# A change to a kernel

A Trainium2 kernel in raw Bass. Each change is traced through the code before it is run; then its result is given, and at the end why.

## The inputs

The reference program's inputs, by name, type and shape:

~~~text
x: float32 [6250, 256]
src: int32 [200000]
dst: int32 [200000]
L0_gnn_W: float32 [512, 256]
L0_gnn_b: float32 [256]
L0_mix_Wqkv: float32 [256, 768]
L0_mix_Wout: float32 [256, 256]
L0_mix_gamma: float32 [256]
L0_ffn_router_w: float32 [8, 256]
L0_ffn_w1: float32 [8, 256, 256]
L0_ffn_b1: float32 [8, 256]
L0_ffn_w2: float32 [8, 256, 256]
L0_ffn_b2: float32 [8, 256]
~~~

## The kernel

This version passes the check below. Parts that the changes do not touch are left out, as marked.

~~~python
from collections import namedtuple
from contextlib import ExitStack
import concourse.bass as bass
from concourse import mybir
F32 = mybir.dt.float32
F16 = mybir.dt.float16
I32 = mybir.dt.int32
U32 = mybir.dt.uint32
ALU = mybir.AluOpType
ACT = mybir.ActivationFunctionType
AX = mybir.AxisListType
P = 128
NODES = 6250
EDGES = 200000
D = 256
KC = D // P
HEADS = 8
DH = D // HEADS
EXPERTS = 8
LN_EPS = 1e-5
NORM_FLOOR = 1e-12
SCALE = DH ** -0.5
RSQRT_MAGIC = 0x5F3759DF
RSQRT_UNSCALE = -1.0 / 8192
BLOCKS = -(-NODES // P)
LAST_ROWS = NODES - (BLOCKS - 1) * P
NODES_PAD = BLOCKS * P
EDGES_PER_NODE = EDGES // NODES
TILES = BLOCKS * P * EDGES_PER_NODE // P
EDGE_TILES = -(-EDGES // P)
TILE_NODES = P // EDGES_PER_NODE
SETS = 12
GROUP_TILES, GROUP_SPAN = 2, 11
SET_GROUPS = P // GROUP_SPAN
SET_TILES = SET_GROUPS * GROUP_TILES
SET_ROWS = SET_GROUPS * GROUP_SPAN
DENSE_TILES = SETS * SET_TILES
GROUPS_IN_ALL = SETS * SET_GROUPS
KEYS = BLOCKS * GROUP_SPAN
KEY_COLS = KEYS + KEYS % 2
HALF_HI = (range(0, BLOCKS // 2), range(BLOCKS // 2, BLOCKS))
HALF_KEYS = [slice(h.start * GROUP_SPAN, h.stop * GROUP_SPAN) for h in HALF_HI]
BUILD_BUFS = 3
DOH_RING = 8
DOH_BATCH = 4
MULT_CHUNK = 7
GATHER_TILES = EDGE_TILES - DENSE_TILES
ZONE_TILES = 16
ZONES = -(-GATHER_TILES // ZONE_TILES)
ZONE_NODES = ZONE_TILES * TILE_NODES
ZONE_BACK = (P - ZONE_NODES) // 2
SET_NODES = SET_TILES * TILE_NODES
SET_BACK = (P - SET_NODES) // 2
FAR_ZONES = TILES // ZONE_TILES
SUM_COLS = NODES_PAD + P
CHUNK = 7
CHUNKS = BLOCKS // CHUNK
GROUP_CHUNKS = (range(0, 1), range(1, 3), range(3, 5), range(5, 7))
GROUPS = len(GROUP_CHUNKS)
GROUP_MOST = 2 * CHUNK
PIECES = (range(0, 7), range(7, 21), range(21, 35), range(35, 42), range(42, 49))
PIECES_OF = ((0,), (1,), (2,), (3, 4))
RING = 24
OH_RING = 16
OH_BATCH = 4
GATHERS_PER_WAIT = 8
LEAD = 8
HI_ON_VECTOR = 3
FULL_TILES, LAST_EDGES = divmod(EDGES, P)
REACH, GROUP_REACH = (P - 1) / 2, (GROUP_SPAN - 1) / 2
KV_BUFS = 4
LAG = 2
assert BLOCKS == CHUNK * CHUNKS and DENSE_TILES % DOH_BATCH == 0 and DENSE_TILES % DOH_RING == 0
C_EYE = P
C_IOTA = 384
C_MASK = 512
C_COLS = 640
WEIGHT_LOADS = 10
Q_LINKS, SPLIT_LINKS = 3, 1
HEAD_LINKS = 32
ROUTE_LINKS, PICK_LINKS = 9, 7
B1_TILES, B2_TILES = 4, 3
B1_DENSE, B2_DENSE = 2.1, 2.7
BUILD_COST, HI_COST, FINISH_COST = 0.46, 0.23, 0.6
HEAD0_TILES = (4, 4, 8)
MAIN_RATE = 2.6
EARLY_EXPERTS = 6
# ... lines 88 to 91 left out
def zone_start(z):
    return TILE_NODES * (DENSE_TILES + z * ZONE_TILES) - ZONE_BACK
def set_start(s):
    return s * SET_NODES - SET_BACK
def sum_col(node):
    return node + ZONE_BACK
def zone_ends(tiles):
    return [j // ZONE_TILES for j in tiles if j % ZONE_TILES == ZONE_TILES - 1 or j == GATHER_TILES - 1]
def dense_pieces():
    pieces = []
    for s in range(SETS):
        for g in range(SET_GROUPS):
            pieces.append((BUILD_COST, Build(s, g)))
            if g == 2 and s:
                pieces.append((FINISH_COST, Finish(s - 1)))
        for h in range(0, BLOCKS, MULT_CHUNK):
            pieces.append((HI_COST * MULT_CHUNK, Mult(s, range(h, h + MULT_CHUNK))))
    return pieces + [(FINISH_COST, Finish(SETS - 1))]
def plan_b():
    units, pieces, given, spent, tile = [], dense_pieces(), 0.0, 0.0, 0
    for kind, tiles, budget in (("b1", B1_TILES, B1_DENSE), ("b2", B2_TILES, B2_DENSE)):
        for k in range(BLOCKS):
            given += budget
            now = []
            while pieces and spent < given:
                spent += pieces[0][0]
                now.append(pieces.pop(0)[1])
            half = len(now) // 2
            units.append(Unit(kind, k, range(tile, tile + tiles), now[:half], now[half:]))
            tile += tiles
    assert not pieces
    return units, tile
UNITS, B_TILES = plan_b()
B1_UNITS, B2_UNITS = UNITS[:BLOCKS], UNITS[BLOCKS:]
HEAD0_PARTS = [range(B_TILES + sum(HEAD0_TILES[:n]), B_TILES + sum(HEAD0_TILES[:n + 1])) for n in range(3)]
MAIN_TILE = HEAD0_PARTS[-1].stop
MAIN_ZONE = -(-B_TILES // ZONE_TILES) if B_TILES % ZONE_TILES else B_TILES // ZONE_TILES
def main_steps():
    count = [0, 0] + [min(GATHER_TILES - MAIN_TILE, int(MAIN_RATE * k)) for k in range(BLOCKS * EXPERTS - LAG + 1)]
    return [(*divmod(k, EXPERTS), range(MAIN_TILE + count[k], MAIN_TILE + count[k + 1]))
            for k in range(BLOCKS * EXPERTS)]
STEPS = main_steps()
assert STEPS[-1][2].stop == GATHER_TILES
def dense_uses(pieces):
    return [("set", p.set) for p in pieces if isinstance(p, Finish)]
def use_order():
    order = ["base", "place", "flag"]
    for u in B1_UNITS:
        order += [("xn", u.block), *dense_uses(u.before), *dense_uses(u.after)]
        order += [("zone", z) for z in zone_ends(u.tiles)]
    order += ["k_col", "k_row"]
    for u in B2_UNITS:
        order += [*dense_uses(u.before), *dense_uses(u.after)] + [("zone", z) for z in zone_ends(u.tiles)]
    order += [("zone", z) for z in zone_ends(HEAD0_PARTS[0])] + [("q", 0), "context"]
    order += [("zone", z) for part in HEAD0_PARTS[1:] for z in zone_ends(part)] + [("tokens", 0)]
    for m, e, tiles in STEPS:
        if e == 0:
            order.append(("logits", m))
        if e == 1 and m + 1 < BLOCKS:
            order.append(("q", m + 1))
        if e == 2:
            order.append(("combine", m))
        if e == 3:
            order.append(("bias", m))
        order += [("zone", z) for z in zone_ends(tiles)]
        if e == EXPERTS - 1 and m + 1 < BLOCKS:
            order.append(("tokens", m + 1))
    return order
USE = {name: n for n, name in enumerate(use_order())}
HALF_OF = {(s, g, h): (s * SET_GROUPS + g) * 2 + h for s in range(SETS) for g in range(SET_GROUPS) for h in (0, 1)}
def windows_of(b):
    zones = [z for z in range(ZONES) if -P < zone_start(z) - b * P < P]
    sets = [s for s in range(SETS) if -P < set_start(s) - b * P < P]
    return sets, zones
def stand_alone(engine, passed):
    engine.sem_inc(passed, 1)
def gps_kernel(nc, x, src, dst, gnn_w, gnn_b, wqkv, wout, gamma, router_wt, w1, b1t, w2, b2, consts, out):
    with ExitStack() as ctx:
        def sb(name, cols, dt=F32, rows=P):
            return ctx.enter_context(nc.sbuf_tensor("sb_" + name, [rows, cols], dt))
        def bank(name):
            return ctx.enter_context(nc.psum_tensor("ps_" + name, [P, 512], F32))
        def sem(name):
            return ctx.enter_context(nc.semaphore(name))
        table = nc.dram_tensor("xn_table", [NODES_PAD, 2 * D], F16, kind="Internal").ap()
        xnt_dram = nc.dram_tensor("xn_transposed", [BLOCKS * P, D], F32, kind="Internal").ap()
        kv_dram = nc.dram_tensor("keys_values", [NODES_PAD, 2 * D], F32, kind="Internal").ap()
# ... lines 179 to 250 left out
        WE = EXPERTS * KC * D
        w1_sb = arena[:, 0:WE].rearrange("p (e k h) -> p e k h", e=EXPERTS, k=KC)
        w2_sb = arena[:, WE:2 * WE].rearrange("p (e k h) -> p e k h", e=EXPERTS, k=KC)
        def buf(tensor, n, first=0):
            return tensor[:, first + n * D:first + (n + 1) * D]
        def halves(ap):
            return ap.rearrange("p (k c) -> p k c", k=KC)
        def by_head(ap):
            return ap.rearrange("p (h c) -> p h c", h=HEADS)
# ... lines 260 to 287 left out
        PLACE_SLOT = RING - 6
# ... lines 289 to 325 left out
        tile_i = small_i[:, 0:GROUP_MOST]
        top_i = small_i[:, 8:16].bitcast(U32)
        top_ib = small_i[:, 16:24].bitcast(U32)
        const_landed, dst_landed, idx_landed = sem("const_landed"), sem("dst_landed"), sem("idx_landed")
        x_landed = [sem(f"x_landed{c}") for c in range(CHUNKS)]
        weights_landed = sem("weights_landed")
        experts_landed = [sem(f"expert_landed{e}") for e in range(EXPERTS)]
        passed = sem("passed")
        base_made, sums_cleared = sem("base_made"), sem("sums_cleared")
        cleared = sem("cleared")
        place_row_made = sem("place_row_made")
        stats_made = sem("stats_made")
        stat_chain, rstd_made = sem("stat_chain"), sem("rstd_made")
        xn_made, hi_made, lo_made = sem("xn_made"), sem("hi_made"), sem("lo_made")
        rows_stored = sem("rows_stored")
        far_chain, far_reduced, flag_made = sem("far_chain"), sem("far_reduced"), sem("flag_made")
        edge_chain, dist_made, rel_made = sem("edge_chain"), sem("dist_made"), sem("rel_made")
        landed = [sem(f"gather_landed{r}") for r in range(RING)]
        tiles_used = sem("tiles_used")
        onehot_made = sem("onehot_made")
        dense_onehots = sem("dense_onehots")
        half_built, half_evicted = sem("half_built"), sem("half_evicted")
        set_summed, set_copied, set_added = sem("set_summed"), sem("set_copied"), sem("set_added")
        placed = sem("placed")
        zone_copied = sem("zone_copied")
        zone_added = sem("zone_added")
        turn_filled, turn_read = sem("turn_filled"), sem("turn_read")
        pre_idx, pre_landed = sem("pre_idx"), sem("pre_landed")
        pre_chain, pre_onehots, pre_summed = sem("pre_chain"), sem("pre_onehots"), sem("pre_summed")
        pre_copied, pre_turned, pre_added = sem("pre_copied"), sem("pre_turned"), sem("pre_added")
        xb_landed = [sem("xb_landed0"), sem("xb_landed1")]
        xn_copied = sem("xn_copied")
        kv_filled = sem("kv_filled")
        kv_copied = sem("kv_copied")
        xnt_stored = [sem("xnt_stored0"), sem("xnt_stored1")]
        kv_stored = [sem("kv_stored0"), sem("kv_stored1")]
        k_maxed = sem("k_maxed")
# ... lines 363 to 380 left out
        def wait(engine, semaphore, value):
            if value > 0:
                engine.wait_ge(semaphore, value)
        def rows_of(b):
            return LAST_ROWS if b == BLOCKS - 1 else P
        def zone_bank(z):
            return zone_sum[0] if z < MAIN_ZONE else zone_sum[(z - MAIN_ZONE + 1) % 2]
        @block.sync
        def _(sp):
# ... lines 390 to 417 left out
            def load_xb(b):
                sp.dma_start(x_b[b % 2], x[b * P:(b + 1) * P, :]).then_inc(xb_landed[b % 2], 16)
# ... lines 420 to 433 left out
            def load_kv(b):
                n, rows = b % KV_BUFS, rows_of(b)
                keys = kv_dram[b * P:b * P + rows, 0:D]
                values = kv_dram[b * P:b * P + rows, D:2 * D].rearrange("p (k c) -> p k c", k=KC)
                sp.dma_start(k_b[n][0:rows], keys).then_inc(k_landed[n], 16)
                sp.dma_start(v_b[n][0:rows, :, 0:P], values).then_inc(k_landed[n], 16)
            def load_block(b):
                sp.dma_start(xnt[b % 2], xnt_dram[b * P:(b + 1) * P, :]).then_inc(xnt_landed[b % 2], 16)
                sp.dma_start(x_in[b % 2], x[b * P:(b + 1) * P, :]).then_inc(xin_landed[b % 2], 16)
            last_finish = max(u.block for u in B2_UNITS if Finish(SETS - 1) in u.before + u.after)
            def load_expert(e):
                sp.dma_start(w1_sb[:, e, :, :], w1[e].rearrange("(k p) h -> p k h", p=P)).then_inc(experts_landed[e], 16)
                sp.dma_start(w2_sb[:, e, :, :], w2[e].rearrange("(k p) h -> p k h", p=P)).then_inc(experts_landed[e], 16)
# ... lines 447 to 472 left out
        def _(pool):
            ends = P * SET_TILES
            pool.iota(rel_wide[:, 0:DENSE_TILES].bitcast(I32), [[SET_NODES, SETS], [0, SET_TILES]],
                      base=set_start(0), channel_multiplier=0)
            full = (TILES - DENSE_TILES) // ZONE_TILES
            done = DENSE_TILES + full * ZONE_TILES
            pool.iota(rel_wide[:, DENSE_TILES:done].bitcast(I32), [[ZONE_NODES, full], [0, ZONE_TILES]],
                      base=zone_start(0), channel_multiplier=0)
            if done < TILES:
                pool.iota(rel_wide[:, done:TILES].bitcast(I32), [[0, TILES - done]], base=zone_start(full),
                          channel_multiplier=0)
            pool.iota(key_number.bitcast(I32), [[1, KEY_COLS]], base=0, channel_multiplier=0).then_inc(base_made, 1)
            pool.iota(row_number.bitcast(I32), [[1, GROUP_SPAN]], base=0, channel_multiplier=0).then_inc(place_row_made, 1)
            pool.wait_ge(place_row_made, 1)
            pool.tensor_copy(row_float, row_number.bitcast(I32)).then_inc(place_row_made, 1)
            pool.wait_ge(place_row_made, 2)
            pool.wait_ge(far_chain, 1)
            pool.tensor_tensor(
                place_row.rearrange("p (g c) -> p g c", c=GROUP_SPAN),
                rel_wide[0:1, 0:DENSE_TILES:GROUP_TILES].unsqueeze(2).to_broadcast([1, GROUPS_IN_ALL, GROUP_SPAN]),
                row_float.unsqueeze(1).to_broadcast([1, GROUPS_IN_ALL, GROUP_SPAN]),
                ALU.add).then_inc(place_row_made, 1)
            pool.wait_ge(idx_landed, 16)
            pool.wait_ge(cleared, 1)
            pool.wait_ge(rows_stored, 16 * len(PIECES))
            def gather(tile_idx, place, signal):
                pool.indirect_dma_start(ring3[:, place, 0:2 * D], None, table,
                                        bass.IndirectOffsetOnAxis(tile_idx, 0)).then_inc(signal, 16)
            pool.wait_ge(flag_made, 1)
            some_far = pool.value_load(flag[0:1, 0:1], min_val=0, max_val=P * NODES_PAD)
            with pool.If(some_far > 0):
                with pool.Fori(0, FAR_ZONES) as z:
                    pool.wait_ge(pre_summed, z * BLOCKS + 1)
                    pool.tensor_copy(idx_now[:, :],
                                     idx[:, bass.ds(z * ZONE_TILES, ZONE_TILES)]).then_inc(pre_idx, 1)
                    pool.wait_ge(pre_idx, z + 1)
                    stand_alone(pool, passed)
                    for j in range(ZONE_TILES):
                        gather(idx_now[:, j:j + 1], j, pre_landed)
                pool.wait_ge(pre_summed, FAR_ZONES * BLOCKS + 1)
            for j in range(GATHER_TILES):
                if j % GATHERS_PER_WAIT == 0:
                    pool.wait_ge(tiles_used, j + GATHERS_PER_WAIT)
                    stand_alone(pool, passed)
                if j == PLACE_SLOT:
                    pool.wait_ge(cleared, 2)
                gather(idx[:, DENSE_TILES + j:DENSE_TILES + j + 1], j % RING, landed[j % RING])
        @block.tensor
        def _(pe):
            pe.sem_inc(tiles_used, RING)
            pe.sem_inc(expert_filled, len(act_h))
            pe.sem_inc(pre_summed, 1)
            def sum_tiles(tiles):
                for j in tiles:
                    z, place = divmod(j, ZONE_TILES)
                    first, last = place == 0, j in (z * ZONE_TILES + ZONE_TILES - 1, GATHER_TILES - 1)
                    oh, rows = onehot3[:, j % OH_RING, :], ring3[:, j % RING, :]
                    if first:
                        if z == MAIN_ZONE:
                            pe.wait_ge(set_copied, SETS)
                        wait(pe, zone_copied, z if z < MAIN_ZONE else z - 1)
                    pe.wait_ge(landed[j % RING], (j // RING + 1) * 16)
                    pe.wait_ge(onehot_made, j // OH_BATCH + 1)
                    pe.matmul(zone_bank(z)[:, 0:D], oh, rows[:, 0:D], start=first, stop=False, skip_group_check=True)
                    pe.matmul(zone_bank(z)[:, 0:D + 1], oh, rows[:, D:2 * D + 1], start=False, stop=last,
                              skip_group_check=True).then_inc(tiles_used, 1)
            def turn(use, ins):
                pe.wait_ge(turn_read, USE[use])
                for k in range(KC):
                    t = pe.transpose(turned[:, k * P:(k + 1) * P], ins[:, k * P:(k + 1) * P], eye)
                return t
            def turn_zones(tiles):
                for z in zone_ends(tiles):
                    pe.wait_ge(zone_copied, z + 1)
                    turn(("zone", z), zone_sb[z % 2]).then_inc(turn_filled, 1)
            def dense(pieces):
                for p in pieces:
                    if isinstance(p, Build):
                        build_group(p.set * SET_GROUPS + p.group)
                    elif isinstance(p, Mult):
                        multiply(p.set, p.chunk)
                    else:
                        place_set(p.set)
            def build_group(g):
                pe.wait_ge(dense_onehots, g * GROUP_TILES // DOH_BATCH + 1)
                for h in (0, 1):
                    q = g * 2 + h
                    wait(pe, half_evicted, q - BUILD_BUFS + 1)
                    keys = HALF_KEYS[h]
                    for n in range(GROUP_TILES):
                        place = (g * GROUP_TILES + n) % DOH_RING
                        mm = pe.matmul(build[q % BUILD_BUFS][:, 0:keys.stop - keys.start], lo_onehot3[:, place, :],
                                       key_onehot3[:, place, keys], start=n == 0, stop=n == GROUP_TILES - 1,
                                       skip_group_check=True)
                    mm.then_inc(half_built, 1)
            def multiply(s, chunk):
                first_half = chunk.stop <= HALF_HI[0].stop
                pe.wait_ge(half_evicted, (s + 1) * SET_GROUPS * 2 - first_half)
                wait(pe, set_copied, s)
                for h in chunk:
                    pe.matmul(set_sum[0:SET_ROWS, 0:D], adj3[:, h, :], rows16[:, h, 0:D], start=h == 0, stop=False,
                              skip_group_check=True)
                    mm = pe.matmul(set_sum[0:SET_ROWS, 0:D + 1], adj3[:, h, :], rows16[:, h, D:2 * D + 1],
                                   start=False, stop=h == BLOCKS - 1, skip_group_check=True)
                if chunk.stop == BLOCKS:
                    mm.then_inc(set_summed, 1)
            def place_set(s):
                pe.wait_ge(set_copied, s + 1)
                pe.wait_ge(placed, s + 1)
                pe.wait_ge(turn_read, USE["set", s])
                to = place_onehot[s % 2][0:SET_ROWS, :]
                for k in range(KC):
                    pe.matmul(turned[:, k * P:(k + 1) * P], set_sb[0:SET_ROWS, k * P:(k + 1) * P], to,
                              start=True, stop=True, skip_group_check=True)
                pe.matmul(turned[:, D:D + 1], to, set_sb[0:SET_ROWS, D:D + 1], start=True, stop=True,
                          skip_group_check=True).then_inc(turn_filled, 1)
            pe.wait_ge(far_chain, 1)
            pe.matmul(turned[:, 0:GROUPS_IN_ALL], ones[0:1, :], rel_wide[0:1, 0:DENSE_TILES:GROUP_TILES],
                      start=True, stop=True, skip_group_check=True).then_inc(turn_filled, 1)
            pe.wait_ge(place_row_made, 3)
            pe.wait_ge(turn_read, USE["place"])
            for s in range(SETS):
                mm = pe.matmul(turned[0:SET_ROWS, 2 * P + s:2 * P + s + 1],
                               place_row[:, s * SET_ROWS:(s + 1) * SET_ROWS], ones[0:1, 0:1],
                               start=True, stop=True, skip_group_check=True)
            mm.then_inc(turn_filled, 1)
            pe.wait_ge(far_reduced, 1)
            pe.wait_ge(turn_read, USE["flag"])
            pe.matmul(turned[0:1, 0:1], far_max, ones[:, 0:1], start=True, stop=True).then_inc(turn_filled, 1)
            pe.wait_ge(flag_made, 1)
            some_far = pe.value_load(flag[0:1, 0:1], min_val=0, max_val=P * NODES_PAD)
            with pe.If(some_far > 0):
                with pe.Fori(0, FAR_ZONES) as z:
                    pe.wait_ge(pre_landed, (z + 1) * (16 * ZONE_TILES))
                    stand_alone(pe, passed)
                    with pe.Fori(0, BLOCKS) as w:
                        n = z * BLOCKS + w
                        pe.wait_ge(pre_onehots, n + 1)
                        for j in range(ZONE_TILES):
# ... lines 612 to 614 left out
                            mm = pe.matmul(zone_sum[0][:, 0:D + 1], oh, rows[:, D:2 * D + 1], start=False,
                                           stop=j == ZONE_TILES - 1, skip_group_check=True)
                        mm.then_inc(pre_summed, 1)
                        pe.wait_ge(pre_copied, n + 1)
                        pe.wait_ge(pre_added, n + 1)
# ... lines 620 to 624 left out
            def keys_values(b):
                pe.wait_ge(turn_read, USE["xn", b] + 1)
                wait(pe, kv_copied, b - 1)
                for c in range(KC):
                    mm = pe.matmul(kv_bank[b % 2][:, :], halves(xnt_b[b % 2])[:, c, :], w_kv3[:, c, :],
                                   start=c == 0, stop=c == KC - 1)
                mm.then_inc(kv_filled, 1)
            for u in B1_UNITS:
                pe.wait_ge(xn_copied, u.block + 1)
# ... lines 634 to 646 left out
            def add_context(b):
                n, rows = b % KV_BUFS, rows_of(b)
                pe.wait_ge(k_exped, b + 1)
                for c in range(KC):
                    mm = pe.matmul(context[c], k_b[n][0:rows, c * P:(c + 1) * P], v_b[n][0:rows, c, :],
                                   start=False, stop=b == BLOCKS - 1, skip_group_check=True)
                mm.then_inc(context_summed, 1)
            for u in B2_UNITS:
                dense(u.before)
# ... lines 656 to 659 left out
            def project(b):
                pe.wait_ge(xnt_landed[b % 2], b // 2 * 16 + 16)
                wait(pe, proj_read, 2 * b)
                for c in range(KC):
                    mm = pe.matmul(proj[:, :], halves(xnt[b % 2])[:, c, :], w_aq3[:, c, :],
                                   start=c == 0, stop=c == KC - 1)
                mm.then_inc(proj_filled, 1)
            def turn_q(b):
                pe.wait_ge(q_ready, b + 1)
# ... lines 669 to 676 left out
                for n, (start, degrees) in enumerate(parts):
                    move = start - b * P
                    mm = pe.matmul(turned[:, D:D + 1], shifted16[:, P - move:2 * P - move], degrees,
                                   start=n == 0, stop=n == len(parts) - 1, skip_group_check=True)
                mm.then_inc(turn_filled, 1)
            def mix(b):
                pe.wait_ge(turn_read, USE["q", b] + 1)
                pe.wait_ge(proj_read, 2 * b + 1)
                for c in range(KC):
                    pe.matmul(proj[:, 0:D], sums3[:, c, sum_col(b * P):sum_col(b * P) + P], w_nb3[:, c, :],
                              start=c == 0, stop=c == KC - 1, skip_group_check=True)
                for c in range(KC):
                    mm = pe.matmul(proj[:, D:2 * D], halves(q_turned[:, 0:D])[:, c, :], w_mix3[:, c, :],
                                   start=c == 0, stop=c == KC - 1, skip_group_check=True)
                mm.then_inc(proj_filled, 1)
            def turn_tokens(b):
                pe.wait_ge(tokens_ready, b + 1)
                turn(("tokens", b), tokens).then_inc(turn_filled, 1)
            def route(b):
                pe.wait_ge(turn_read, USE["logits", b])
                for c in range(KC):
                    mm = pe.matmul(turned[:, 0:EXPERTS], halves(tokens_t[b % 2])[:, c, :], router3[:, c, :],
                                   start=c == 0, stop=c == KC - 1, skip_group_check=True)
                mm.then_inc(turn_filled, 1)
            def turn_combine(b):
                pe.wait_ge(turn_read, USE["combine", b])
                pe.wait_ge(combine_made, b + 1)
                pe.transpose(turned[0:EXPERTS, 0:P], combine[b % 2], eye).then_inc(turn_filled, 1)
            def add_b2(b):
                pe.wait_ge(turn_read, USE["bias", b])
                pe.matmul(turned[:, 0:D], combine_t, b2_row[:, :], start=True, stop=True,
                          skip_group_check=True).then_inc(turn_filled, 1)
            def up(b, e):
                wait(pe, hidden_act, b * EXPERTS + e - 1)
                if b == 0:
                    pe.wait_ge(experts_landed[e], 32)
                for j in range(KC):
                    for c in range(KC):
                        mm = pe.matmul(hidden[e % 2][:, j * P:(j + 1) * P],
                                       w1_sb[:, e, c, j * P:(j + 1) * P], halves(tokens_t[b % 2])[:, c, :],
                                       start=c == 0, stop=c == KC - 1, skip_group_check=True)
                mm.then_inc(hidden_filled, 1)
            def down(n):
                e = n % EXPERTS
                pe.wait_ge(hidden_act, n + 1)
                wait(pe, expert_added, n - 1)
                for c in range(KC):
                    mm = pe.matmul(expert[e % 2][:, 0:D], halves(act_h[e % len(act_h)])[:, c, :], w2_sb[:, e, c, :],
                                   start=c == 0, stop=c == KC - 1, skip_group_check=True)
                mm.then_inc(expert_filled, 1)
            project(0)
            sum_tiles(HEAD0_PARTS[0])
# ... lines 729 to 735 left out
            for c in range(KC):
                mm = pe.matmul(proj[:, c * D:(c + 1) * D], halves(ctx_t)[:, c, :], w_out3[:, c, :],
                               start=True, stop=True, skip_group_check=True)
            mm.then_inc(mix_filled, 1)
            turn_zones(HEAD0_PARTS[1])
            pe.wait_ge(mix_ready, 1)
# ... lines 742 to 771 left out
        def _(act):
            def clear_sums(n):
                act.wait_ge(lo_made, n + 1)
                last = n == len(PIECES) - 1
                cols = sums[:, PIECES[n].start * D:KC * SUM_COLS if last else PIECES[n].stop * D]
                act.activation(cols, zeros[:, 0:1].to_broadcast([P, cols.shape[1]]),
                               ACT.Copy).then_inc(sums_cleared, 1)
            for g in range(GROUPS):
                act.wait_ge(rstd_made, g + 1)
                for n in PIECES_OF[g]:
                    for b in PIECES[n]:
                        xb = xn_all[:, b, :]
                        ins = act.activation(xb, xb, ACT.Identity, bias=shift[:, b:b + 1], scale=rstd[:, b:b + 1])
                    ins.then_inc(xn_made, 1)
                    if n < HI_ON_VECTOR:
                        act.wait_ge(xn_made, n + 1)
                        act.activation(rows16[:, PIECES[n].start:PIECES[n].stop, 0:D],
                                       xn_all[:, PIECES[n].start:PIECES[n].stop, :], ACT.Copy).then_inc(hi_made, 1)
            for n in range(len(PIECES)):
                clear_sums(n)
            act.wait_ge(flag_made, 1)
            some_far = act.value_load(flag[0:1, 0:1], min_val=0, max_val=P * NODES_PAD)
            with act.If(some_far > 0):
                with act.Fori(0, FAR_ZONES * BLOCKS) as n:
                    act.wait_ge(pre_summed, n + 2)
                    act.wait_ge(pre_added, n + 1)
                    act.activation(zone_sb[0][:, :], zone_sum[0][:, 0:D + 1], ACT.Copy).then_inc(pre_copied, 1)
                act.wait_ge(pre_added, FAR_ZONES * BLOCKS + 1)
            def copy_zones(tiles):
                for z in zone_ends(tiles):
                    act.wait_ge(tiles_used, min((z + 1) * ZONE_TILES, GATHER_TILES) + RING)
                    wait(act, zone_added, z - 1)
                    act.activation(zone_sb[z % 2][:, :], zone_bank(z)[:, 0:D + 1], ACT.Copy).then_inc(zone_copied, 1)
            def dense(pieces):
                for p in pieces:
                    if isinstance(p, Build):
                        for h in (0, 1):
                            q = (p.set * SET_GROUPS + p.group) * 2 + h
                            act.wait_ge(half_built, q + 1)
                            to = adj3[:, HALF_HI[h].start:HALF_HI[h].stop,
                                      p.group * GROUP_SPAN:(p.group + 1) * GROUP_SPAN]
                            keys = HALF_KEYS[h].stop - HALF_KEYS[h].start
                            act.activation(to, build[q % BUILD_BUFS][:, 0:keys].rearrange(
                                "p (h c) -> p h c", c=GROUP_SPAN), ACT.Copy).then_inc(half_evicted, 1)
                    elif isinstance(p, Mult) and p.chunk.stop == BLOCKS:
                        act.wait_ge(set_summed, p.set + 1)
                        if p.set:
                            act.wait_ge(turn_filled, USE["set", p.set - 1] + 1)
                        act.activation(set_sb[0:SET_ROWS, :], set_sum[0:SET_ROWS, 0:D + 1],
                                       ACT.Copy).then_inc(set_copied, 1)
            def make_xn(b):
                act.wait_ge(xb_landed[b % 2], b // 2 * 16 + 16)
                act.activation(xn_b, x_b[b % 2], ACT.Identity, bias=shift[:, b:b + 1],
                               scale=rstd[:, b:b + 1]).then_inc(xn_copied, 1)
# ... lines 826 to 840 left out
            def exp_keys(b):
                n, rows = b % KV_BUFS, rows_of(b)
                act.wait_ge(k_shifted, b + 1)
                act.activation(k_b[n][0:rows], k_b[n][0:rows], ACT.Exp).then_inc(k_exped, 1)
            exp_keys(0)
            for u in B2_UNITS:
# ... lines 847 to 851 left out
            def exp_q(b):
                act.wait_ge(proj_read, 2 * b + 1)
                act.activation(q_soft, q_soft, ACT.Exp).then_inc(q_exped, 1)
            def copy_q(b):
                act.wait_ge(turn_filled, USE["q", b] + 1)
                act.activation(q_turned, turned[:, 0:D + 1], ACT.Copy).then_inc(turn_read, 1)
            def copy_tokens(b):
                act.wait_ge(turn_filled, USE["tokens", b] + 1)
                act.activation(tokens_t[b % 2], turned[:, 0:D], ACT.Copy).then_inc(turn_read, 1)
            def gelu(b, e):
                act.wait_ge(hidden_filled, b * EXPERTS + e + 1)
                act.wait_ge(expert_filled, b * EXPERTS + e + 1)
                for j in range(KC):
                    ins = act.activation(halves(act_h[e % len(act_h)])[:, j, :], hidden[e % 2][:, j * P:(j + 1) * P],
                                         ACT.Gelu, bias=b1_col[:, e * KC + j:e * KC + j + 1])
                ins.then_inc(hidden_act, 1)
# ... lines 868 to 892 left out
        def _(dve):
            dve.sem_inc(pre_added, 1)
            class Chain:
                def __init__(self, done, before, links=0):
                    self.done, self.before, self.links = done, before, links
                def link(self, ins, meanwhile=None):
                    self.links += 1
                    ins.then_inc(self.done, 1)
                    if meanwhile:
                        next(meanwhile, None)
                    dve.wait_ge(self.done, self.before + self.links)
            def rsqrt(chain, v, y, h, bits, meanwhile=None):
                chain.link(dve.tensor_scalar(bits, v.bitcast(I32), 1, None, ALU.logical_shift_right), meanwhile)
                chain.link(dve.tensor_scalar(y.bitcast(I32), bits, -1.0, float(RSQRT_MAGIC), ALU.mult, ALU.add),
                           meanwhile)
                for _ in range(3):
                    chain.link(dve.tensor_tensor(h, v, y, ALU.mult), meanwhile)
                    chain.link(dve.scalar_tensor_tensor(out=h, in0=h, scalar=-0.5, in1=y, op0=ALU.mult,
                                                        op1=ALU.mult), meanwhile)
                    chain.link(dve.scalar_tensor_tensor(out=y, in0=h, scalar=1.5, in1=y, op0=ALU.add,
                                                        op1=ALU.mult), meanwhile)
# ... lines 914 to 946 left out
            def take_stats(g):
                blocks = [b for c in GROUP_CHUNKS[g] for b in range(c * CHUNK, (c + 1) * CHUNK)]
                for n, b in enumerate(blocks):
                    if b % CHUNK == 0:
                        dve.wait_ge(x_landed[b // CHUNK], 16)
                    ins = dve.bn_stats(stats[g % 2][:, 6 * n:6 * n + 6], xn_all[:, b, :])
                    if b == blocks[-1]:
                        ins.then_inc(stats_made, 1)
                    yield
            def measure_groups():
                by_group = (P, GROUPS_IN_ALL, GROUP_TILES)
                dve.wait_ge(turn_filled, USE["base"] + 1)
                dve.scalar_tensor_tensor(
                    out=group_rel.rearrange("p (g t) -> p g t", t=GROUP_TILES),
                    in0=rel_wide[:, 0:DENSE_TILES].rearrange("p (g t) -> p g t", t=GROUP_TILES), scalar=-GROUP_REACH,
                    in1=turned[:, 0:GROUPS_IN_ALL].unsqueeze(2).to_broadcast(by_group),
                    op0=ALU.add, op1=ALU.subtract).then_inc(turn_read, 1)
                dve.wait_ge(turn_read, USE["base"] + 1)
                dve.scalar_tensor_tensor(out=group_out, in0=group_rel, scalar=-1.0, in1=group_rel, op0=ALU.mult,
                                         op1=ALU.max).then_inc(dist_made, 1)
# ... lines 967 to 987 left out
            def make_lo(n):
                piece = slice(PIECES[n].start, PIECES[n].stop)
                dve.wait_ge(hi_made, n + 1)
                dve.tensor_tensor(rows16[:, piece, D:2 * D], xn_all[:, piece, :], rows16[:, piece, 0:D],
                                  ALU.subtract).then_inc(lo_made, 1)
# ... lines 993 to 1025 left out
            def make_onehot(place, rel_col):
                return dve.tensor_scalar(onehot3[:, place, :], iota16[:, :], rel_col, None, ALU.is_equal)
            some_far = dve.value_load(flag[0:1, 0:1], min_val=0, max_val=P * NODES_PAD)
            with dve.If(some_far > 0):
                dve.wait_ge(sums_cleared, len(PIECES))
                dve.tensor_scalar(dist, dist, REACH, None, ALU.is_gt).then_inc(far_chain, 1)
                dve.wait_ge(far_chain, 2)
# ... lines 1033 to 1055 left out
            dve.tensor_scalar(rel_pairs, rel_wide.unsqueeze(2).to_broadcast([P, TILES, 2]), REACH, None,
                              ALU.add).then_inc(rel_made, 1)
            dve.wait_ge(turn_filled, USE["place"] + 1)
            dve.memset(ring3[:, PLACE_SLOT:RING, 2 * D:2 * D + 1], 1.0).then_inc(cleared, 1)
            dve.tensor_copy(shifted16[:, :], cst[:, 0:3 * P])
            dve.wait_ge(rel_made, 1)
            def compare(to, numbers, pairs, cols):
                tiles = to.shape[1]
                return dve.tensor_tensor(
                    to.rearrange("p t (c two) -> p t c two", two=2),
                    numbers.rearrange("p (c two) -> p c two", two=2).unsqueeze(1).to_broadcast(
                        [P, tiles, cols // 2, 2]),
                    pairs.unsqueeze(2).to_broadcast([P, tiles, cols // 2, 2]), ALU.is_equal)
            def make_onehots(j):
                if j >= GATHER_TILES:
                    return
                tiles = min(OH_BATCH, GATHER_TILES - j)
                place = j % OH_RING
                dve.wait_ge(tiles_used, j + tiles + RING - OH_RING)
                compare(onehot3[:, place:place + tiles, :], iota16[:, :],
                        rel_pairs[:, DENSE_TILES + j:DENSE_TILES + j + tiles, :], P).then_inc(onehot_made, 1)
            def onehots(tiles):
                for j in tiles:
                    if j % OH_BATCH == 0:
                        make_onehots(j + LEAD)
                        yield
            for j in range(0, LEAD, OH_BATCH):
                make_onehots(j)
            dve.wait_ge(idx_landed, 16)
            dve.tensor_scalar(src_hi.bitcast(I32), idx[:, 0:DENSE_TILES], 7, None, ALU.logical_shift_right)
            dve.tensor_scalar(src_lo.bitcast(I32), idx[:, 0:DENSE_TILES], P - 1, None, ALU.bitwise_and)
            dve.tensor_tensor(group_rel, group_out, group_rel, ALU.add).then_inc(edge_chain, 1)
            dve.wait_ge(edge_chain, 2)
            dve.tensor_copy(lo_pairs3, src_lo.bitcast(I32).unsqueeze(2).to_broadcast([P, DENSE_TILES, 2]))
            dve.scalar_tensor_tensor(out=src_hi, in0=src_hi.bitcast(I32), scalar=float(GROUP_SPAN), in1=group_rel,
                                     op0=ALU.mult, op1=ALU.add).then_inc(edge_chain, 1)
            dve.wait_ge(edge_chain, 3)
# ... lines 1093 to 1095 left out
            def make_dense_onehots(n):
                t = n * DOH_BATCH
                if t >= DENSE_TILES:
                    return
                place = t % DOH_RING
                if t >= DOH_RING:
                    dve.wait_ge(half_built, (t + DOH_BATCH - DOH_RING) // GROUP_TILES * 2)
                compare(lo_onehot3[:, place:place + DOH_BATCH, :], iota16[:, :], lo_pairs3[:, t:t + DOH_BATCH, :], P)
                compare(key_onehot3[:, place:place + DOH_BATCH, :], iota_key[:, :],
                        rel_pairs[:, t:t + DOH_BATCH, :], KEY_COLS).then_inc(dense_onehots, 1)
# ... lines 1106 to 1108 left out
            def dense(pieces):
                for p in pieces:
                    if isinstance(p, Build):
                        t = (p.set * SET_GROUPS + p.group + 1) * GROUP_TILES
                        if t % DOH_BATCH == 0:
                            make_dense_onehots(t // DOH_BATCH - 1 + dense_lead)
                    elif isinstance(p, Mult):
                        if p.chunk.start == 0:
                            if p.set >= 2:
                                dve.wait_ge(turn_filled, USE["set", p.set - 2] + 1)
                            dve.tensor_scalar(place_onehot[p.set % 2][0:SET_ROWS, :], iota_w[0:SET_ROWS],
                                              place_col[0:SET_ROWS, p.set:p.set + 1], None,
                                              ALU.is_equal).then_inc(placed, 1)
                    else:
                        add_set(p.set)
            def add_set(s):
                dve.wait_ge(turn_filled, USE["set", s] + 1)
                wait(dve, set_added, s)
                first = sum_col(set_start(s))
                window = sums3[:, :, first:first + P]
                dve.tensor_copy(set_deg[:, s:s + 1], turned[:, D:D + 1])
                dve.tensor_tensor(window, turned3, window, ALU.add).then_inc(set_added, 1)
                dve.wait_ge(set_added, s + 1)
                stand_alone(dve, turn_read)
            def add_zones(tiles):
                for z in zone_ends(tiles):
                    dve.wait_ge(turn_filled, USE["zone", z] + 1)
                    wait(dve, zone_added, z)
                    first = sum_col(zone_start(z))
                    window = sums3[:, :, first:first + P]
                    dve.tensor_tensor(window, turned3, window, ALU.add).then_inc(turn_read, 1)
                    dve.tensor_copy(zone_deg[:, z:z + 1], zone_sb[z % 2][:, D:D + 1]).then_inc(zone_added, 1)
                    dve.wait_ge(turn_read, USE["zone", z] + 1)
            dve.memset(k_max, -3.0e38).then_inc(k_maxed, 1)
            def max_keys(b):
                dve.wait_ge(kv_copied, b + 1)
                dve.wait_ge(k_maxed, b + 1)
                dve.tensor_tensor(k_max, k_max, kv_b[b % 2][:, 0:D], ALU.max).then_inc(k_maxed, 1)
            dve.wait_ge(sums_cleared, len(PIECES))
            for u in B1_UNITS:
                for _ in onehots(u.tiles):
# ... lines 1150 to 1171 left out
            def shift_keys(b):
                n, rows = b % KV_BUFS, rows_of(b)
                dve.wait_ge(k_landed[n], b // KV_BUFS * 32 + 32)
                dve.tensor_tensor(k_b[n][0:rows], k_b[n][0:rows], k_max_row[0:rows],
                                  ALU.subtract).then_inc(k_shifted, 1)
# ... lines 1177 to 1187 left out
            def split_projection(b):
                chain = Chain(q_chain, b * Q_LINKS)
                dve.wait_ge(proj_filled, 2 * b + 1)
                dve.tensor_tensor(self_part, proj[:, 0:D], bias_row[:, :], ALU.add)
                chain.link(dve.tensor_reduce(q_max, by_head(proj[:, D:2 * D]), AX.X, ALU.max))
                dve.tensor_tensor(by_head(q_soft), by_head(proj[:, D:2 * D]),
                                  q_max.unsqueeze(2).to_broadcast([P, HEADS, DH]),
                                  ALU.subtract).then_inc(proj_read, 1)
                assert chain.links == SPLIT_LINKS
            def soften_q(b):
                chain = Chain(q_chain, b * Q_LINKS, SPLIT_LINKS)
                dve.wait_ge(q_exped, b + 1)
                chain.link(dve.tensor_reduce(q_sum, by_head(q_soft), AX.X, ALU.add))
                chain.link(dve.reciprocal(q_sum, q_sum))
                dve.tensor_tensor(by_head(q_soft), by_head(q_soft),
                                  q_sum.unsqueeze(2).to_broadcast([P, HEADS, DH]), ALU.mult).then_inc(q_ready, 1)
            def invert_degrees(b, meanwhile=None):
                chain = Chain(head_chain, b * HEAD_LINKS)
                dve.wait_ge(turn_read, USE["q", b] + 1)
                chain.link(dve.tensor_tensor(inv_deg, q_turned[:, D:D + 1], far_deg[:, b:b + 1], ALU.add), meanwhile)
                chain.link(dve.tensor_scalar(inv_deg, inv_deg, 1.0, None, ALU.max), meanwhile)
                chain.link(dve.reciprocal(inv_deg, inv_deg), meanwhile)
                return chain
            def take_parts(b, chain, meanwhile=None):
                dve.wait_ge(proj_filled, 2 * b + 2)
                dve.scalar_tensor_tensor(out=g_out, in0=proj[:, 0:D], scalar=inv_deg, in1=self_part,
                                         op0=ALU.mult, op1=ALU.add)
                chain.link(dve.bn_stats(st6, proj[:, D:2 * D]), meanwhile)
                stand_alone(dve, passed)
                chain.link(dve.bn_aggr(mv, st6), meanwhile)
                dve.scalar_tensor_tensor(out=mixed, in0=proj[:, D:2 * D], scalar=mv[:, 0:1], in1=gamma_row[:, :],
                                         op0=ALU.subtract, op1=ALU.mult).then_inc(proj_read, 1)
            def find_norms(b, chain, meanwhile=None):
                chain.link(dve.tensor_scalar(g_out, g_out, 0.0, None, ALU.max), meanwhile)
                chain.link(dve.tensor_tensor_reduce(g_square, g_out, g_out, 1.0, 0.0, ALU.mult, ALU.add,
                                                    sq_var[:, 0:1]), meanwhile)
                chain.link(dve.tensor_scalar(sq_var[:, 1:2], mv[:, 1:2], LN_EPS, None, ALU.add), meanwhile)
                rsqrt_scaled(chain, sq_var, inv_norms, h2, small_i[:, 24:26], meanwhile)
                dve.tensor_scalar(inv_norms[:, 1:2], inv_norms[:, 1:2], RSQRT_UNSCALE, None, ALU.mult)
                chain.link(dve.tensor_scalar(inv_norms[:, 0:1], inv_norms[:, 0:1], RSQRT_UNSCALE, 1.0 / NORM_FLOOR,
                                             ALU.mult, ALU.min), meanwhile)
            def join_parts(b, chain, meanwhile=None):
                dve.wait_ge(xin_landed[b % 2], b // 2 * 16 + 16)
                chain.link(dve.scalar_tensor_tensor(out=partly, in0=g_out, scalar=inv_norms[:, 0:1],
                                                    in1=x_in[b % 2], op0=ALU.mult, op1=ALU.add), meanwhile)
                chain.link(dve.scalar_tensor_tensor(out=x_mid, in0=mixed, scalar=inv_norms[:, 1:2], in1=partly,
                                                    op0=ALU.mult, op1=ALU.add), meanwhile)
                chain.link(dve.bn_stats(st6b, x_mid), meanwhile)
                stand_alone(dve, passed)
                chain.link(dve.bn_aggr(mvb, st6b), meanwhile)
                chain.link(dve.tensor_scalar(var_b, mvb[:, 1:2], LN_EPS, None, ALU.add), meanwhile)
            def make_tokens(b, chain, meanwhile=None):
                rsqrt_scaled(chain, var_b, inv_b, h_b, small_i[:, 26:27], meanwhile)
                chain.link(dve.tensor_scalar(inv_b, inv_b, RSQRT_UNSCALE, None, ALU.mult), meanwhile)
                dve.tensor_scalar(tokens, x_mid, mvb[:, 0:1], inv_b, ALU.subtract, ALU.mult).then_inc(tokens_ready, 1)
            def start_output(b, chain):
                dve.wait_ge(tokens_ready, b + 1)
                wait(dve, out_stored[b % 2], b // 2 * 16)
                chain.link(dve.tensor_tensor(out_sb[b % 2], x_mid, tokens, ALU.add))
                assert chain.links == HEAD_LINKS
# ... lines 1248 to 1265 left out
            def weigh(b):
                chain = Chain(route_chain, b * ROUTE_LINKS, PICK_LINKS)
                dve.wait_ge(tanh_made, b + 1)
                dve.tensor_scalar(route1, tanh_gap, 0.5, 0.5, ALU.mult, ALU.add)
                chain.link(dve.tensor_scalar(route2, tanh_gap, -0.5, 0.5, ALU.mult, ALU.add))
                chain.link(dve.tensor_scalar(comb_part, pick1, route1, None, ALU.mult))
                dve.scalar_tensor_tensor(out=combine[b % 2], in0=pick2, scalar=route2, in1=comb_part,
                                         op0=ALU.mult, op1=ALU.add).then_inc(combine_made, 1)
                assert chain.links == ROUTE_LINKS
                dve.wait_ge(combine_made, b + 1)
            def add_expert(n):
                b, e = divmod(n, EXPERTS)
                dve.wait_ge(expert_filled, n + len(act_h) + 1)
                wait(dve, expert_added, n)
                dve.scalar_tensor_tensor(out=out_sb[b % 2], in0=expert[e % 2][:, 0:D],
                                         scalar=combine[b % 2][:, e:e + 1], in1=out_sb[b % 2],
                                         op0=ALU.mult, op1=ALU.add).then_inc(expert_added, 1)
            def add_bias(b):
                dve.wait_ge(turn_filled, USE["bias", b] + 1)
                dve.wait_ge(expert_added, b * EXPERTS + 1)
                dve.tensor_tensor(out_sb[b % 2], turned[:, 0:D], out_sb[b % 2], ALU.add).then_inc(turn_read, 1)
                dve.wait_ge(turn_read, USE["bias", b] + 1)
# ... lines 1288 to 1356 left out
def constants():
    import numpy as np
    c = np.zeros((P, C_COLS), np.float32)
    c[np.arange(P), C_EYE + np.arange(P)] = 1.0
    c[:, C_IOTA:C_IOTA + P] = np.arange(P)
    c[:, C_MASK:C_MASK + P] = np.kron(np.eye(P // DH), np.ones((DH, DH)))
    return c
def kernel(x, src, dst, L0_gnn_W, L0_gnn_b, L0_mix_Wqkv, L0_mix_Wout, L0_mix_gamma, L0_ffn_router_w,
# ... lines 1365 to 1371 left out
    def by_tile(edges, filler):
        filled = np.concatenate([edges, np.full(spare, filler, edges.dtype)])
        return np.ascontiguousarray(filled.reshape(TILES, P).T)
# ... lines 1375 to 1391 left out
    args = [nc.dram_tensor(name, a.shape, mybir.dt.from_np(a.dtype), kind="ExternalInput").ap()
            for name, a in arrays.items()]
    out = nc.dram_tensor("out", (NODES, D), F32, kind="ExternalOutput").ap()
# ... lines 1395 to 1398 left out
~~~

## The check

Each version is built for the chip and then run in the instruction-level simulator with its race detector on. The run must end, and the outputs must be finite and agree with the reference within bounds. A version can fail by a data race, a semaphore race, a deadlock, NaN or inf, wrong values, a read of memory that it has not written, or a refusal by the build. The simulator fills memory that was never written with NaN and refuses most reads of bytes that still belong to an earlier tile. The race detector takes semaphore waits and drains, with what follows from them, as order. Queue order serves between TensorE's matmuls and transposes, except in the row-tile case below; on another engine it does not order a compute instruction's write after an earlier compute instruction's read, whatever the distance. It also counts as data races, when nothing orders them, two engines on one PSUM bank and 32-partition quadrant, reads included; two matmuls from different row tiles of one tiling mode into one bank and quadrant; and two Pool instructions in which different Q7 cores both read or both write the same 16 partitions, the cores being counted from each operand's start partition. A wait on an engine's compute instruction covers its earlier compute instructions. Most reads of SBUF or PSUM bytes last written under another tensor's name are refused, padding included.

## Change 1, to the kernel above

~~~diff
--- before.py
+++ after.py
@@ -132,6 +132,12 @@
             for k in range(BLOCKS * EXPERTS)]
 STEPS = main_steps()
 assert STEPS[-1][2].stop == GATHER_TILES
+TILE_CALLS = [u.tiles for u in UNITS] + HEAD0_PARTS + [tiles for _, _, tiles in STEPS]
+GROUP_LASTS = sorted({t[-1] for t in TILE_CALLS if len(t)} | set(range(ZONE_TILES - 1, GATHER_TILES, ZONE_TILES)))
+GROUP_OF_TILE = [n for n, (a, b) in enumerate(zip([-1] + GROUP_LASTS, GROUP_LASTS)) for _ in range(b - a)]
+assert len(GROUP_OF_TILE) == GATHER_TILES
+def groups_through(tile):
+    return GROUP_OF_TILE[tile] + 1
 def dense_uses(pieces):
     return [("set", p.set) for p in pieces if isinstance(p, Finish)]
 def use_order():
@@ -341,7 +347,7 @@
         far_chain, far_reduced, flag_made = sem("far_chain"), sem("far_reduced"), sem("flag_made")
         edge_chain, dist_made, rel_made = sem("edge_chain"), sem("dist_made"), sem("rel_made")
         landed = [sem(f"gather_landed{r}") for r in range(RING)]
-        tiles_used = sem("tiles_used")
+        groups_used = sem("groups_used")
         onehot_made = sem("onehot_made")
         dense_onehots = sem("dense_onehots")
         half_built, half_evicted = sem("half_built"), sem("half_evicted")
@@ -511,15 +517,14 @@
                         gather(idx_now[:, j:j + 1], j, pre_landed)
                 pool.wait_ge(pre_summed, FAR_ZONES * BLOCKS + 1)
             for j in range(GATHER_TILES):
-                if j % GATHERS_PER_WAIT == 0:
-                    pool.wait_ge(tiles_used, j + GATHERS_PER_WAIT)
+                if j % GATHERS_PER_WAIT == 0 and j >= RING:
+                    pool.wait_ge(groups_used, groups_through(j + GATHERS_PER_WAIT - 1 - RING))
                     stand_alone(pool, passed)
                 if j == PLACE_SLOT:
                     pool.wait_ge(cleared, 2)
                 gather(idx[:, DENSE_TILES + j:DENSE_TILES + j + 1], j % RING, landed[j % RING])
         @block.tensor
         def _(pe):
-            pe.sem_inc(tiles_used, RING)
             pe.sem_inc(expert_filled, len(act_h))
             pe.sem_inc(pre_summed, 1)
             def sum_tiles(tiles):
@@ -534,8 +539,10 @@
                     pe.wait_ge(landed[j % RING], (j // RING + 1) * 16)
                     pe.wait_ge(onehot_made, j // OH_BATCH + 1)
                     pe.matmul(zone_bank(z)[:, 0:D], oh, rows[:, 0:D], start=first, stop=False, skip_group_check=True)
-                    pe.matmul(zone_bank(z)[:, 0:D + 1], oh, rows[:, D:2 * D + 1], start=False, stop=last,
-                              skip_group_check=True).then_inc(tiles_used, 1)
+                    mm = pe.matmul(zone_bank(z)[:, 0:D + 1], oh, rows[:, D:2 * D + 1], start=False, stop=last,
+                                   skip_group_check=True)
+                    if j in GROUP_LASTS:
+                        mm.then_inc(groups_used, 1)
             def turn(use, ins):
                 pe.wait_ge(turn_read, USE[use])
                 for k in range(KC):
@@ -799,7 +806,7 @@
                 act.wait_ge(pre_added, FAR_ZONES * BLOCKS + 1)
             def copy_zones(tiles):
                 for z in zone_ends(tiles):
-                    act.wait_ge(tiles_used, min((z + 1) * ZONE_TILES, GATHER_TILES) + RING)
+                    act.wait_ge(groups_used, groups_through(min((z + 1) * ZONE_TILES, GATHER_TILES) - 1))
                     wait(act, zone_added, z - 1)
                     act.activation(zone_sb[z % 2][:, :], zone_bank(z)[:, 0:D + 1], ACT.Copy).then_inc(zone_copied, 1)
             def dense(pieces):
@@ -1071,7 +1078,8 @@
                     return
                 tiles = min(OH_BATCH, GATHER_TILES - j)
                 place = j % OH_RING
-                dve.wait_ge(tiles_used, j + tiles + RING - OH_RING)
+                if j + tiles > OH_RING:
+                    dve.wait_ge(groups_used, groups_through(j + tiles - OH_RING - 1))
                 compare(onehot3[:, place:place + tiles, :], iota16[:, :],
                         rel_pairs[:, DENSE_TILES + j:DENSE_TILES + j + tiles, :], P).then_inc(onehot_made, 1)
             def onehots(tiles):
~~~

### Trace

1. The diff, hunk by hunk.
 - Module level: adds `TILE_CALLS`, `GROUP_LASTS`, `GROUP_OF_TILE`, an assert and `groups_through`.
 - Semaphores: `tiles_used` becomes `groups_used`.
 - Pool: the ring wait runs only for `j >= RING`, in group units. The `stand_alone` for j = 0, 8, 16 goes with it.
 - PE: the initial `pe.sem_inc(tiles_used, RING)` goes. In `sum_tiles` only a tile in `GROUP_LASTS` increments.
 - Act: `copy_zones` waits in group units.
 - DVE: `make_onehots` waits only when `j + tiles > OH_RING`, in group units.
 - No buffer, bank or shape changes. `ring3`, `onehot3` and `zone_bank` are the memories guarded by the new counts.

2. Constants. `EDGE_TILES` = 1563, `SET_GROUPS` = 11, `SET_TILES` = 22, `DENSE_TILES` = 264, so `GATHER_TILES` = 1299. B1 covers tiles 0..195 in fours and B2 covers 196..342 in threes. The head parts are 343..346, 347..350 and 351..358, and `MAIN_TILE` = 359. `main_steps` has counts 0, 0, 0, 2, 5, 7, ..., capped at 940, so steps hold 0, 2 or 3 tiles and the last is smaller or empty.

3. Does the group table build? `if len(t)` skips empty ranges before `t[-1]`. The passing assert says that the final step stops at 1299. The last nonempty call therefore ends at 1298, and 1298 enters the set. Zipping `[-1] + GROUP_LASTS` with `GROUP_LASTS` gives b - a entries per group, which sum to 1298 + 1 = 1299. The assert holds. `UNITS`, `HEAD0_PARTS` and `STEPS` all stand above the new lines, and none of the new names hides an old one.

4. Does the count mean what the waits assume? Tiles are numbered in PE program order, and `if j in GROUP_LASTS: mm.then_inc(groups_used, 1)` fires once per group. After tile `GROUP_LASTS[n]` the value is n + 1, which is what `groups_through` returns for any tile of group n. The TensorE page of the Trainium skill states that MATMULs start and complete in program order, so the increment on a group's last matmul covers the unsignalled matmuls before it. Only PE increments the semaphore, so no other increment can satisfy a wait.

5. Gather ring, by hand. For j = 0, 8 and 16 the batches fill slots 0..23, none used by an earlier gather of this loop. The old waits asked for 8, 16 and 24 against an initial 24 raised by PE's first instruction, so they ordered nothing. The far branch's use of the ring is still ended by `pool.wait_ge(pre_summed, FAR_ZONES * BLOCKS + 1)`.
 At j = 24 the batch overwrites tiles 0..7 and waits for `groups_through(7)` = 2. B1's second group ends at tile 7, so this is exact. At j = 1296 the index is 1279 and the slots hold tiles 1272..1274. Waiting for the group holding 1279 covers them. Every index is at least 7 and below 1299. No overwrite races.

6. Does dropping `stand_alone` at j = 0, 8, 16 leave some wait unserved? `passed` is only incremented in the printed lines. With the waits gone there is nothing there to detach. The `cleared` wait at j = 18 sits directly in front of its gather, as before.

7. One-hot ring, by hand. j = 0, 4, 8, 12 give j + tiles = 4, 8, 12, 16, none above 16, and places 0, 4, 8, 12 are fresh in this loop. j = 16 rewrites place 0, held by tiles 0..3, and waits `groups_through(3)` = 1, whose group ends at tile 3. j = 220 rewrites the slots of tiles 204..207. The wait is for the group of 207, a zone end and also the end of B2's fourth unit. The last batch, j = 1296 with 3 tiles, waits for tile 1282, and its slots held 1280..1282. The protection is exact or later than before, so no write precedes PE's read.

8. `copy_zones`: for z = 0 the wait is the group of tile 15, and 15 is in `GROUP_LASTS` through `range(ZONE_TILES - 1, ...)`. For the last zone `min(...) - 1` = 1298 is a last too. Zone ends are always group lasts, so Act neither reads a bank before its stop matmul nor waits for the next zone's tiles. That second point matters, because PE's next zone waits on `zone_copied`. It closes.

9. The real suspicion: coarser counts can wait for work that itself needs the waiter. Does DVE wait for a group whose later tiles need a one-hot that DVE has yet to make? At trip j DVE calls `make_onehots(j + 8)` and needs tile j - 5. One-hots through j + 7 already exist. A group is at most one call long and is cut at zone ends.
 - B1, j = 8: tile 3 ends its group, so nothing extra is waited for.
 - B2: j - 5 lies in a group ending at j - 3 or earlier, and those one-hots exist.
 - Head: j = 344 needs 339, the end of unit 337..339. j = 348 needs 343, so PE through 346. j = 352 needs 347, so PE through 350. j = 356 needs 351, alone in its group because 351 is a zone end.
 - Main: steps have at most 3 tiles, so the group ends by j - 3.

10. Could PE stop between the first and last tile of such a group on something that DVE gives later? Inside `sum_tiles` the waits are `landed`, `onehot_made` and, at a zone's first tile, `zone_copied` and `set_copied`. Zone ends split groups, so the zone waits can only precede a group's first tile. The old count needed tile j - 5 itself, hence the same call already started past those waits. The remaining tiles need only landed rows and existing one-hots. This rests on the PE calls being those of `TILE_CALLS`; `sum_tiles(HEAD0_PARTS[0])` is printed, while the B and main calls are in omitted lines.

11. Can Pool close a cycle? A batch at J waits for the group of J - 17. The longest group is 352..358, seven tiles, so its end is at most J - 11, with rows from an earlier batch. The wait for those rows does not depend on batch J. PE's group also needs one-hots at most J - 11. The one-hot batch starting at 4m waits for a group ending at most at 4m - 7, again strictly earlier. The dependencies descend, so no cycle appears.

12. Leftover names: the printed uses of `tiles_used` (Pool, PE start, `sum_tiles`, `copy_zones`, `make_onehots`) are all replaced. Whether an omitted line names it cannot be seen. Values stay below the old 1323, and no instruction or operand is new in kind.

13. Weighing. Races are excluded because each group wait reaches at least the tile of the old wait. Deadlock was the likeliest fault and closes on the group bound: seven tiles at most, cut at every zone end. The riskiest access is DVE's rewrite of `onehot3` at j + LEAD = 360, closed by `groups_through(j + tiles - OH_RING - 1)` reaching 350 inside a call already begun. What remains is risk from unseen calls. The forecast is a pass.

Verdict before the run: it passes the check (chance of passing: 90 in 100).

### Result

The version passed the check. It also gave the right result on a Trainium2 chip.

## Why change 1 passed

A near version deadlocked:

~~~text
DeadlockException: Deadlock detected!
simulate(): machine quiescent with 5 timeline(s) still parked — deadlock:
  Core 0: PE waits for ACT, ACT waits for PE.
  The program has branches, so an instruction said to be still to come may never run.
  Core 0: PE is stuck at I-8169 (EventSemaphore, just before kernel.py:540): zone_copied (Sem170) is 13 and must be >= 14. ACT I-19760 (Activation, kernel.py:810) would add 1, but comes 1 instruction after I-19759, where ACT is stuck; 68 more instructions would add to it.
[cut]
~~~

From that version to this one:

~~~diff
--- before.py
+++ after.py
@@ -133,7 +133,8 @@
 STEPS = main_steps()
 assert STEPS[-1][2].stop == GATHER_TILES
-TILE_GROUPS = [t for t in [u.tiles for u in UNITS] + HEAD0_PARTS + [tiles for _, _, tiles in STEPS] if len(t)]
-GROUP_OF_TILE = [n for n, t in enumerate(TILE_GROUPS) for _ in t]
-assert [j for t in TILE_GROUPS for j in t] == list(range(GATHER_TILES))
+TILE_CALLS = [u.tiles for u in UNITS] + HEAD0_PARTS + [tiles for _, _, tiles in STEPS]
+GROUP_LASTS = sorted({t[-1] for t in TILE_CALLS if len(t)} | set(range(ZONE_TILES - 1, GATHER_TILES, ZONE_TILES)))
+GROUP_OF_TILE = [n for n, (a, b) in enumerate(zip([-1] + GROUP_LASTS, GROUP_LASTS)) for _ in range(b - a)]
+assert len(GROUP_OF_TILE) == GATHER_TILES
 def groups_through(tile):
     return GROUP_OF_TILE[tile] + 1
@@ -541,6 +542,6 @@
                     mm = pe.matmul(zone_bank(z)[:, 0:D + 1], oh, rows[:, D:2 * D + 1], start=False, stop=last,
                                    skip_group_check=True)
-                if len(tiles):
-                    mm.then_inc(groups_used, 1)
+                    if j in GROUP_LASTS:
+                        mm.then_inc(groups_used, 1)
             def turn(use, ins):
                 pe.wait_ge(turn_read, USE[use])
~~~

`copy_zones` for zone z waits for the group of the zone's last tile. Below `MAIN_ZONE`, PE may not start the next zone until that copy is done (`wait(pe, zone_copied, z if z < MAIN_ZONE else z - 1)`); from `MAIN_ZONE` on it may run one zone ahead. A group running past a zone end into another zone below `MAIN_ZONE` would therefore make each engine wait for the other. Here `| set(range(ZONE_TILES - 1, GATHER_TILES, ZONE_TILES))` ends a group at every zone end, and `if j in GROUP_LASTS:` inside the tile loop signals there, before the next tile's `zone_copied` wait.

The near version signalled once per call, after its last tile. B1 units of four tiles start on multiples of four, and zone 12 ends at tile 207, the last of unit 205..207. Zone 13 ends at tile 223, the first of unit 223..225. PE stops at tile 224, zone 14's first, with `zone_copied` "is 13 and must be >= 14". The increment that ACT needs comes only after tile 225. The printed part of the message does not name ACT's semaphore at I-19759, but it says "ACT waits for PE", and `groups_used` is the only semaphore raised by PE that `copy_zones` waits on. Its counts fit 82 zones: 13 copied, one blocked, 68 more.

The deciding rule comes from the code and the message: a signal must precede any wait whose release depends on it. Matmuls complete in program order (the Trainium skill's TensorE page), so a group's last matmul speaks for the earlier ones.

The trace in hindsight. The forecast was right. Step 8 decided it, finding zone ends always group lasts and saying why that matters; step 10 added that zone waits precede only a group's first tile.

Step 9 is false in one place: "the group ends by j - 3". At j = 360 in the main part, `make_onehots(368)` needs tile 355, in group 352..358, which ends at 358 = j - 2. One-hots through 367 already exist, so the conclusion stands.

Steps 10 and 12 rested on left-out lines: the B and main `sum_tiles` calls, and unseen uses of `tiles_used`. The run's completion settles both as far as the check goes.

To carry over. When per-item semaphore increments are merged into one per group, check that no group spans a point where the producer itself waits for something that a consumer gives only after that group's signal; list the group boundaries against those waits, here tile 223 in unit 223..225.
